# A change to a kernel

A Trainium2 kernel in Tile for eight cores. Each change is traced through the code before it is run; then its result is given, and at the end why.

## The inputs

From the reference program:

~~~python
kernel_name = 'mk_cond_resid_d2_seqx_r4_d364fd'
~~~

The reference program's inputs, by name, type and shape, before any split over the cores:

~~~text
x: bfloat16 [32, 256, 256]
cond_1024: bfloat16 [32, 256]
L0_cond_router_w: bfloat16 [8, 256]
L0_cond_router_t_w: bfloat16 [8, 256]
L0_cond_router_bias: bfloat16 [8]
L0_cond_sw1: bfloat16 [512, 256]
L0_cond_sw3: bfloat16 [512, 256]
L0_cond_sw2: bfloat16 [256, 512]
L0_cond_rw1: bfloat16 [8, 128, 256]
L0_cond_rw2: bfloat16 [8, 256, 128]
L1_cond_Wx: bfloat16 [256, 256]
L1_cond_Wh: bfloat16 [256, 256]
L1_cond_b: bfloat16 [256]
~~~

## The kernel

This version passes the check below.

~~~python
from concourse import mybir
import concourse.bass as bass
from concourse.libnrt import PhysicalAddress
from concourse.masks import make_identity
from concourse.replica_groups import get_dma_mask_from_physical
BF = mybir.dt.bfloat16
F32 = mybir.dt.float32
U32 = mybir.dt.uint32
ACT = mybir.ActivationFunctionType
OP = mybir.AluOpType
AX = mybir.AxisListType
ET = mybir.EngineType
NB, T, C, E = 4, 256, 256, 8
S, L, W = 8, 32, 10
BS = NB * S
NG = L // 4
TOL = 2.0**-7
CHUNKS = [(22, 2), (24, 4), (28, 4), (0, 4), (4, 4), (8, 4), (12, 4), (16, 4), (20, 2)]
NCH = len(CHUNKS)
RUNS = [(c, False) for c in CHUNKS[:3]] + [(c, True) for c in CHUNKS[3:]] + [(c, True) for c in [(22, 2), (24, 4), (28, 2), (30, 1), (31, 1)]]
NR = len(RUNS)
UNITS = [(0, 4), (4, 4), (8, 4), (12, 4), (16, 4), (20, 4), (24, 2), (26, 2), (28, 2), (30, 1), (31, 1)]
NU = len(UNITS)
GORD = [5, 6, 7, 0, 1, 2, 3, 4]
def input_shard_spec():
    r = ("core_a", "core_b", "hbm")
    return {"x": (r, None, None), "cond_1024": (r, None)}
def mask(src, dst):
    return get_dma_mask_from_physical(src.phys, dst.phys)
def kernel(tc, ins, outs):
    nc = tc.nc
    x, cond = ins["x"], ins["cond_1024"]
    out = outs[0]
    with (
        tc.sbuf_pool(name="const", bufs=1) as cp,
        tc.sbuf_pool(name="work", bufs=2) as wp,
        tc.tile_pool(name="dram", bufs=1, space=bass.MemoryType.DRAM) as dp,
    ):
        pid = nc.sync.partition_id()
        xT = cp.tile([128, 2, NB, T], BF, name="xT")
        w1T = cp.tile([128, 2, 512], BF, name="w1T")
        w3T = cp.tile([128, 2, 512], BF, name="w3T")
        r1T = [cp.tile([128, 2, 512], BF, name=f"r1T{q}") for q in range(2)]
        w2T = cp.tile([128, 4, 256], BF, name="w2T")
        r2T = cp.tile([128, 1, 2048], BF, name="r2T")
        r1 = ins["L0_cond_rw1"].rearrange("e h d -> (e h) d")
        nc.sync.dma_start_transpose(out=xT[:].rearrange("p k b t -> p k (b t)"), in_=x.rearrange("b t d -> (b t) d"))
        for q in range(2):
            nc.sync.dma_start_transpose(out=r1T[q][:], in_=r1[q * 512 : (q + 1) * 512, :])
        nc.sync.dma_start_transpose(out=w1T[:], in_=ins["L0_cond_sw1"][:, :])
        nc.sync.dma_start_transpose(out=w3T[:], in_=ins["L0_cond_sw3"][:, :])
        nc.sync.dma_start_transpose(out=w2T[:], in_=ins["L0_cond_sw2"][:, :])
        nc.sync.dma_start_transpose(out=r2T[:], in_=ins["L0_cond_rw2"].rearrange("e d h -> (e d) h"))
        rw = cp.tile([128, 256], BF, name="rw")
        rwT = cp.tile([128, 2, 32], BF, name="rwT")
        rbB = cp.tile([128, E], BF, name="rbB")
        wh = cp.tile([128, 2, 256], BF, name="wh")
        wx = cp.tile([128, 2, 256], BF, name="wx")
        bm = cp.tile([128, 256], BF, name="bm")
        every = cp.tile([128, NG, 8, 256], BF, name="every")
        mine = cp.tile([128, NG, 256], BF, name="mine")
        ones = cp.tile([128, 2 * BS], BF, name="ones")
        warm = cp.tile([128, 512], BF, name="warm")
        flags = cp.tile([128, 8, 1], F32, name="flags")
        gsb = cp.tile([128, 128], BF, name="gsb")
        ident = cp.tile([128, 128], BF, name="ident")
        iota = cp.tile([128, E], F32, name="iota")
        nc.vector.memset(rw[:], 0.0)
        nc.vector.memset(warm[:], 0.5)
        nc.vector.memset(bm[:], 0.0)
        nc.vector.memset(ones[:], 1.0)
        nc.vector.memset(gsb[:], 0.0)
        nc.scalar.dma_start(out=rw[0:8, :], in_=ins["L0_cond_router_w"][:, :])
        nc.scalar.dma_start(out=rw[8:16, :], in_=ins["L0_cond_router_t_w"][:, :])
        nc.scalar.dma_start(out=rw[16:20, :], in_=cond[:, :])
        nc.scalar.dma_start(out=bm[0:1, :], in_=ins["L1_cond_b"][:].unsqueeze(0))
        make_identity(nc, ident[:])
        nc.scalar.dma_start(out=rbB[:], in_=ins["L0_cond_router_bias"][:].unsqueeze(0).broadcast_to([128, E]))
        nc.scalar.preload_act_table_set("gelu_and_others")
        nc.sync.dma_start(out=wx[:], in_=ins["L1_cond_Wx"].rearrange("(k p) m -> p k m", p=128))
        nc.sync.dma_start(out=wh[:], in_=ins["L1_cond_Wh"].rearrange("(k p) m -> p k m", p=128))
        for e in range(E):
            nc.vector.memset(iota[:, e : e + 1], float(e))
        xv = xT[:].rearrange("p k b (s j) -> p k j (b s)", j=L)
        xc = cp.tile([128, 2, L, BS], BF, name="xc")
        x1 = cp.tile([128, 2, L, BS], BF, name="x1")
        hist = cp.tile([128, 2, L, BS], BF, name="hist")
        hm0 = cp.tile([128, 2, NB, S + 1], BF, name="hm0")
        condB = cp.tile([128, 2, 4, NB, S], BF, name="condB")
        gT = cp.tile([128, NG, E, 128], BF, name="gT")
        gd = dp.tile([NG * E, 128], BF, name="gd")
        def cols(t, k, j0, nj):
            return t[:, k, j0 : j0 + nj, :].rearrange("p j q -> p (j q)")
        with (
            tc.psum_pool(name="lps", bufs=4) as lp,
            tc.psum_pool(name="yps", bufs=1) as yp,
            tc.psum_pool(name="ops", bufs=1) as op_,
            tc.psum_pool(name="hps", bufs=1) as hp,
            tc.sbuf_pool(name="deep", bufs=NCH) as dpp,
        ):
            with tc.collective(replica_groups=[list(range(8))], shared_outs=[every[:], flags[:]], sems=NU + 1) as cc:
                cc.wait_entry_barrier(synchronizes=[])
                with tc.manual_schedule(engines={ET.PE, ET.Activation, ET.DVE}):
                    st = {}
                    def l0p():
                        return lp.tile([128, 512], F32, name="l0p", tag="l0p")
                    wm = l0p()
                    def heat(n):
                        for _ in range(n):
                            nc.tensor.matmul(wm[:], warm[:, 0:128], warm[:], start=True, stop=True)
                    heat(7)
                    def xcopy(n):
                        sl = slice(GORD[n] * 4, GORD[n] * 4 + 4)
                        (nc.scalar.copy if n % 2 else nc.vector.tensor_copy)(out=xc[:, :, sl, :], in_=xv[:, :, sl, :])
                    wps = op_.tile([128, 512], BF, name="op")[:, 0:64].rearrange("p (k n) -> p k n", k=2)
                    for k in range(2):
                        nc.tensor.transpose(wps[:, k, :], rw[:, k * 128 : (k + 1) * 128], ident[:, 0:32])
                    heat(2)
                    for n in range(8):
                        xcopy(n)
                    nc.vector.tensor_copy(out=rwT[:], in_=wps)
                    condT = rwT[:, :, 16:20]
                    for k in range(2):
                        nc.vector.tensor_copy(out=condB[:, k], in_=condT[:, k].unsqueeze(1).unsqueeze(3).broadcast_to([128, 4, NB, S]))
                    nc.vector.tensor_copy(out=hm0[:, :, :, 0], in_=condT)
                    def first(c, key, wT, post):
                        j0, nj = CHUNKS[c]
                        n = nj * BS
                        fs = []
                        for m in range(4):
                            for k in range(2):
                                def f(m=m, k=k):
                                    if m == 0 and k == 0:
                                        st[c, key] = l0p()
                                    nc.tensor.matmul(st[c, key][:, m * n : (m + 1) * n], wT[:, k, m * 128 : (m + 1) * 128], cols(xc, k, j0, nj), start=(k == 0), stop=(k == 1))
                                    if m == 3 and k == 1:
                                        post(st[c, key][:, 0 : 4 * n], n)
                                fs.append(f)
                        return fs
                    def fA(c):
                        def post(p, n):
                            tha = wp.tile([128, 512], BF, name="tha")[:, 0 : 4 * n]
                            nc.scalar.activation(tha, p, ACT.Tanh, scale=0.5)
                            u = wp.tile([128, 512], BF, name="u")[:, 0 : 4 * n]
                            nc.vector.scalar_tensor_tensor(u, tha, 1.0, p, OP.add, OP.mult)
                            st[c, "u"] = u
                        return first(c, "A", w1T, post)
                    def fG(c):
                        def post(p, n):
                            v = dpp.tile([128, 512], BF, name="v")[:, 0 : 4 * n]
                            nc.vector.scalar_tensor_tensor(v, st[c, "u"], 1.0 / 6.0, p, OP.mult, OP.mult)
                            st[c, "v"] = v
                        return first(c, "G", w3T, post)
                    def fR(c, q):
                        def post(p, n):
                            ge = dpp.tile([128, 512], BF, name=f"ge{q}")[:, 0 : 4 * n]
                            nc.scalar.activation(ge, p, ACT.Gelu)
                            st[c, "ge", q] = ge
                        return first(c, f"R{q}", r1T[q], post)
                    for f in fR(0, 0) + fR(1, 0):
                        f()
                    lg = yp.tile([128, 2, 128], F32, name="y")[:, 0, 0 : NG * E].rearrange("p (c e) -> p c e", e=E)
                    for k in range(2):
                        nc.tensor.matmul(lg, condB[:, k].rearrange("p j b s -> p (j b s)"), rwT[:, k, 8:16].unsqueeze(1).broadcast_to([128, NG, E]), start=(k == 0), stop=False, skip_group_check=True)
                    for g in GORD:
                        for k in range(2):
                            nc.tensor.matmul(lg[:, g, :], cols(xc, k, g * 4, 4), rwT[:, k, 0:8], start=False, stop=(k == 1), skip_group_check=True)
                    th = cp.tile([128, NG, E], F32, name="rth")
                    nc.scalar.activation(th[:], lg, ACT.Tanh, scale=0.5)
                    s = cp.tile([128, NG, E], F32, name="rs")
                    sel = cp.tile([128, NG, E], F32, name="rsel")
                    mx = cp.tile([128, NG, 8], F32, name="rmx")
                    ix = cp.tile([128, NG, 8], U32, name="rix")
                    fx = cp.tile([128, NG, 2], F32, name="rfx")
                    mk = cp.tile([128, NG, E], F32, name="rmk")
                    mk2 = cp.tile([128, NG, E], F32, name="rmk2")
                    ms = cp.tile([128, NG, E], F32, name="rms")
                    dn = cp.tile([128, NG], F32, name="rdn")
                    cz = cp.tile([128, NG], F32, name="rcz")
                    rc = cp.tile([128, NG], F32, name="rrc")
                    hf = cp.tile([128, NG], F32, name="rhf")
                    gt = cp.tile([128, NG, E], BF, name="rgt")
                    iob = iota[:].unsqueeze(1).broadcast_to([128, NG, E])
                    def seg0():
                        nc.vector.tensor_scalar(s[:], th[:], 0.5, 0.5, OP.mult, OP.add)
                        nc.vector.tensor_tensor(sel[:], s[:], rbB[:].unsqueeze(1).broadcast_to([128, NG, E]), OP.add)
                        for g in range(NG):
                            nc.vector.max(mx[:, g, :], sel[:, g, :])
                    def seg1():
                        for g in range(NG):
                            nc.vector.max_index(ix[:, g, :], mx[:, g, :], sel[:, g, :])
                        nc.vector.tensor_copy(out=fx[:], in_=ix[:, :, 0:2])
                    def seg2():
                        nc.vector.tensor_tensor(mk[:], iob, fx[:, :, 0:1].broadcast_to([128, NG, E]), OP.is_equal)
                        nc.vector.tensor_tensor(mk2[:], iob, fx[:, :, 1:2].broadcast_to([128, NG, E]), OP.is_equal)
                        nc.vector.tensor_tensor(mk[:], mk[:], mk2[:], OP.add)
                        nc.vector.tensor_tensor(ms[:], mk[:], s[:], OP.mult)
                        nc.vector.tensor_reduce(dn[:], ms[:], axis=AX.X, op=OP.add)
                    def seg3():
                        nc.vector.tensor_scalar(cz[:], dn[:], 1e-9, None, OP.is_gt)
                        nc.vector.tensor_scalar(rc[:], dn[:], 1e-9, None, OP.add)
                        nc.vector.reciprocal(rc[:], rc[:])
                        nc.vector.scalar_tensor_tensor(rc[:], rc[:], 1.0 / 3.0, cz[:], OP.mult, OP.mult)
                        nc.vector.tensor_scalar(hf[:], cz[:], -1.0 / 6.0, 1.0 / 6.0, OP.mult, OP.add)
                    def seg4():
                        nc.vector.tensor_tensor(ms[:], ms[:], rc[:].unsqueeze(2).broadcast_to([128, NG, E]), OP.mult)
                        nc.vector.tensor_tensor(mk[:], mk[:], hf[:].unsqueeze(2).broadcast_to([128, NG, E]), OP.mult)
                        nc.vector.tensor_tensor(gt[:], ms[:], mk[:], OP.add)
                    def route():
                        gps = op_.tile([128, 512], BF, name="op")[0:64, 0:128]
                        nc.tensor.transpose(gps, gt[:].rearrange("p c e -> p (c e)"), ident[:])
                        nc.vector.tensor_copy(out=gsb[0:64, :], in_=gps)
                        nc.sync.dma_start(out=gd[:], in_=gsb[0:64, :])
                        for g in GORD[2:] + [5]:
                            nc.sync.dma_start(out=gT[:, g], in_=gd[g * E : (g + 1) * E, :].rearrange("e t -> (e t)").unsqueeze(0).broadcast_to([128, E * 128]))
                    def bcast(c):
                        j0, nj = CHUNKS[c]
                        n = nj * BS
                        g, lo = j0 // 4, (j0 % 4) * BS
                        fs = []
                        for q in range(2):
                            for e in range(4):
                                def f(q=q, e=e):
                                    if e == 0:
                                        st[c, "bc", q] = l0p()
                                    i = g * E + q * 4 + e
                                    nc.tensor.matmul(st[c, "bc", q][:, e * n : (e + 1) * n], ident[:, i : i + 1].broadcast_to([128, 128]), gsb[:, lo : lo + n], start=True, stop=True)
                                fs.append(f)
                        return fs
                    def evac(c):
                        j0, nj = CHUNKS[c]
                        n = nj * BS
                        g, lo = j0 // 4, (j0 % 4) * BS
                        for q in range(2):
                            nc.scalar.copy(out=gT[:, g, q * 4 : q * 4 + 4, lo : lo + n], in_=st.pop((c, "bc", q))[:, 0 : 4 * n].rearrange("p (e t) -> p e t", e=4))
                    def gate(c):
                        j0, nj = CHUNKS[c]
                        n = nj * BS
                        g, lo = j0 // 4, (j0 % 4) * BS
                        for q in range(2):
                            hg = wp.tile([128, 512], BF, name=f"hg{q}")[:, 0 : 4 * n]
                            if (c, "bc", q) in st:
                                nc.vector.tensor_tensor(hg, st[c, "ge", q], st[c, "bc", q][:, 0 : 4 * n], OP.mult)
                            else:
                                nc.vector.tensor_tensor(hg.rearrange("p (e t) -> p e t", e=4), st[c, "ge", q].rearrange("p (e t) -> p e t", e=4), gT[:, g, q * 4 : q * 4 + 4, lo : lo + n], OP.mult)
                            st[c, "hg", q] = hg
                    def sY(c):
                        j0, nj = CHUNKS[c]
                        n = nj * BS
                        fs = []
                        parts = (0, 1, 2) if c < NCH - 1 else (1, 2, 0)
                        for part in parts:
                            for m in range(2):
                                for k in range(4):
                                    def f(part=part, m=m, k=k):
                                        if part == parts[0] and m == 0 and k == 0:
                                            st[c, "y"] = yp.tile([128, 2, 128], F32, name="y") if c < NCH - 1 else l0p()[:, 0:256].rearrange("p (m n) -> p m n", m=2)
                                        y = st[c, "y"]
                                        lo = m * 128
                                        if part == 0:
                                            lhsT, rhs = w2T[:, k, lo : lo + 128], st[c, "v"][:, k * n : (k + 1) * n]
                                        else:
                                            e = (part - 1) * 4 + k
                                            lhsT, rhs = r2T[:, 0, e * 256 + lo : e * 256 + lo + 128], st[c, "hg", part - 1][:, k * n : (k + 1) * n]
                                        nc.tensor.matmul(y[:, m, 0:n], lhsT, rhs, start=(part == parts[0] and m == 0 and k == 0), stop=(part == parts[2] and k == 3), skip_group_check=True)
                                        if part == parts[2] and m == 1 and k == 3:
                                            sl = slice(j0, j0 + nj)
                                            nc.vector.tensor_tensor(x1[:, :, sl, :], y[:, :, 0:n].rearrange("p m (j q) -> p m j q", j=nj), xc[:, :, sl, :], OP.add)
                                    fs.append(f)
                        return fs
                    bank = {}
                    def xw(r, par):
                        j0, nj = RUNS[r][0]
                        ns = len(range(par, nj, 2))
                        p = hp.tile([128, 2, 2, BS], F32, name=f"h{par}", tag=f"h{par}")
                        bank[r, par] = p
                        for m in range(2):
                            ms_ = slice(m * 128, (m + 1) * 128)
                            nc.tensor.matmul(p[:, 0:ns, m, :], bm[:, ms_], ones[:, 0 : ns * BS], start=(m == 0), stop=False, skip_group_check=True)
                            for k in range(2):
                                nc.tensor.matmul(p[:, 0:ns, m, :], wx[:, k, ms_], x1[:, k, j0 + par : j0 + nj : 2, :], start=False, stop=False, skip_group_check=True)
                    prev = [None]
                    def step(r, jj):
                        (j0, nj), main = RUNS[r]
                        j = j0 + jj
                        if jj < 2:
                            xw(r, jj)
                        p = bank[r, jj % 2]
                        if prev[0] is not None:
                            for k in range(2):
                                for m in range(2):
                                    nc.tensor.matmul(p[:, jj // 2, m, :], wh[:, k, m * 128 : (m + 1) * 128], prev[0][:, k], start=False, stop=(k == 1), skip_group_check=True)
                        src = p[:, jj // 2]
                        if main:
                            dst = nxt = hist[:, :, j, :]
                        elif j == L - 1:
                            dst, nxt = hm0[:, :, :, 1 : S + 1], hm0[:, :, :, 0:S]
                            src = src.rearrange("p m (b s) -> p m b s", s=S)
                        else:
                            dst = nxt = wp.tile([128, 2, BS], BF, name="hw")[:]
                        nc.scalar.activation(dst, src, ACT.Tanh)
                        prev[0] = nxt
                    def place(u):
                        j0, nj = UNITS[u]
                        b = j0 // 4
                        lo = (j0 - b * 4) * BS
                        return b, slice(lo, lo + nj * BS)
                    def early_out(u):
                        b, ps = place(u)
                        xh = wp.tile([128, 2, 128], BF, name="xh")
                        sl = slice(b * 4, b * 4 + 4)
                        nc.vector.tensor_tensor(xh[:], x1[:, :, sl, :].rearrange("p m j q -> p m (j q)"), hist[:, :, sl, :].rearrange("p m j q -> p m (j q)"), OP.add)
                        def fin():
                            p = op_.tile([128, 256], F32, name="op")
                            for m in range(2):
                                nc.tensor.matmul(p[:, m * 128 : (m + 1) * 128], xh[:, m], ident[:], start=(m == 0), stop=True, skip_group_check=True)
                            nc.vector.tensor_copy(out=mine[:, b, :], in_=p[:])
                        return fin
                    def late_x1(b):
                        st["o", b] = l0p()[:, 0:256]
                        for m in range(2):
                            nc.tensor.matmul(st["o", b][:, m * 128 : (m + 1) * 128], cols(x1, m, b * 4, 4), ident[:], start=(m == 0), stop=False, skip_group_check=True)
                        if b == NG - 1:
                            st["last"] = l0p()[:, 0:128]
                            nc.tensor.matmul(st["last"][96:128], x1[:, 1, L - 1, :], ident[:], start=True, stop=False, skip_group_check=True)
                    def late_out(u):
                        j0, nj = UNITS[u]
                        b, ps = place(u)
                        for m in range(2):
                            p = st["last"] if u == NU - 1 and m else st["o", b][:, m * 128 : (m + 1) * 128]
                            nc.tensor.matmul(p[ps], cols(hist, m, j0, nj), ident[:], start=False, stop=True, skip_group_check=True)
                        if u < NU - 1:
                            nc.vector.tensor_copy(out=mine[ps, b, :], in_=st["o", b][ps])
                        else:
                            nc.vector.tensor_copy(out=mine[ps, b, 0:128], in_=st["o", b][ps, 0:128])
                            nc.scalar.copy(out=mine[ps, b, 128:256], in_=st["last"][ps])
                    def R(c):
                        return fR(c, 0) + fR(c, 1)
                    pro = [seg0, seg1] + fR(2, 0) + fR(0, 1) + fR(1, 1) + fR(2, 1)
                    pro += fA(0) + [seg2] + fG(0) + R(3) + [seg3, seg4] + R(4) + R(5) + [route] + R(6) + bcast(0) + [lambda: gate(0)]
                    pro += bcast(1) + [lambda: evac(1)] + fA(1) + sY(0) + fG(1) + R(7)
                    for f in pro:
                        f()
                    extra = [fA(c) + fG(c) for c in range(2, NCH - 1)] + [R(NCH - 1), fA(NCH - 1) + fG(NCH - 1)]
                    emitted = 0
                    pend = None
                    for r in range(NR):
                        (j0, nj), main = RUNS[r]
                        items = []
                        if r + 1 < NCH:
                            gate(r + 1)
                            items = extra[r] + sY(r + 1)
                        for jj in range(nj):
                            k = -(-len(items) // (nj - jj))
                            for f in items[:k]:
                                f()
                            items = items[k:]
                            step(r, jj)
                            j = j0 + jj
                            if pend:
                                pend()
                                pend = None
                            if main and emitted < NU and j - 1 >= UNITS[emitted][0] + UNITS[emitted][1] - 1:
                                if UNITS[emitted][0] < 24:
                                    pend = early_out(emitted)
                                else:
                                    late_out(emitted)
                                emitted += 1
                            if main and j in (20, 21):
                                late_x1(j - 14)
                    late_out(NU - 1)
                    assert emitted == NU - 1
                    hb = hist[:, :, L - 1, :].rearrange("p m (b s) -> p m b s", s=S)[:, :, :, 0 : S - 1]
                    dif = cp.tile([128, 2, NB, S - 1], F32, name="dif")
                    okc = cp.tile([128, 1], F32, name="okc")
                    nc.vector.tensor_tensor(dif[:], hb, hm0[:, :, :, 1:S], OP.subtract)
                    nc.vector.tensor_tensor(dif[:], dif[:], dif[:], OP.mult)
                    nc.vector.tensor_scalar(dif[:], dif[:], TOL * TOL, None, OP.is_le)
                    nc.vector.tensor_reduce(okc[:], dif[:].rearrange("p m b s -> p (m b s)"), axis=AX.X, op=OP.min)
                for arm in tc.SwitchCoreId(engines=[ET.Pool], n=128):
                    base = arm.logical - arm.logical % 8
                    rank = arm.logical % 8
                    pas = [None] * 8
                    for k in range(8):
                        cand = PhysicalAddress(arm.pa.node_id, arm.pa.rid, k)
                        pas[cand.to_logical() - base] = cand
                    for u in range(NU):
                        b, ps = place(u)
                        cc.remote_dma(every[ps, b, rank, :], mine[ps, b, :], remote_sem=cc.sems[u], pid=pas[0].pnc, routing_id=pas[0].rid, dma_engine_mask=mask(arm.pa, pas[0]))
                    if rank == 0:
                        n = sum(mask(pas[r], pas[0]).bit_count() for r in range(8))
                        for u in range(NU):
                            b, ps = place(u)
                            cc.wait_inc(cc.sems[u], n, acquire=[every[ps, b]])
                cc.remote_dma_broadcast_einops(flags[:], okc[:], remote_sem=cc.sems[NU], repeat="R p f -> S p R f")
                cc.wait_inc(cc.sems[NU], 16, acquire=[flags[:]])
            ov = out.rearrange("(r b) (s j) d -> j (b s) r d", r=8, j=L)
            def store():
                with tc.If(pid == 0):
                    for u, (j0, nj) in enumerate(UNITS):
                        for jj in range(nj):
                            nc.sync.dma_start(out=ov[j0 + jj], in_=every[(j0 + jj) % 4 * BS : (j0 + jj) % 4 * BS + BS, j0 // 4])
            store()
            okm = cp.tile([128, 1], F32, name="okm")
            okb = cp.tile([128, 1], BF, name="okb")
            bad = cp.tile([1, 1], mybir.dt.int32, name="bad")
            nc.vector.tensor_reduce(okm[:], flags[:].rearrange("p r f -> p (r f)"), axis=AX.X, op=OP.min)
            nc.vector.tensor_copy(out=okb[:], in_=okm[:])
            tot = yp.tile([128, 2, 128], F32, name="y")
            nc.tensor.matmul(tot[0:1, 0, 0:1], okb[:], ones[:, 0:1], start=True, stop=True)
            nc.vector.tensor_scalar(bad[:], tot[0:1, 0, 0:1], 127.5, None, OP.is_lt)
            redo = nc.values_load(bad[0:1, 0:1], min_val=0, max_val=1)
            with tc.If(redo > 0):
                xs = cp.tile([128, 2, T, NB], BF, name="xs")
                hs = cp.tile([128, 2, T, NB], BF, name="hs")
                hc = cp.tile([128, 2, NB], BF, name="hc")
                for m in range(2):
                    nc.vector.tensor_copy(out=xs[:, m].rearrange("p (s j) b -> p s j b", s=S), in_=x1[:, m].rearrange("p j (b s) -> p s j b", s=S))
                nc.vector.tensor_copy(out=hc[:], in_=hm0[:, :, :, 0])
                with tc.For_i(0, T, 8) as t0:
                    for tt in range(8):
                        t = t0 + tt
                        p = hp.tile([128, 2, 2, BS], F32, name=f"h{tt % 2}", tag=f"h{tt % 2}")[:, 0, :, 0:NB]
                        for m in range(2):
                            ms_ = slice(m * 128, (m + 1) * 128)
                            nc.tensor.matmul(p[:, m, :], bm[:, ms_], ones[:, 0:NB], start=(m == 0), stop=False, skip_group_check=True)
                            for k in range(2):
                                nc.tensor.matmul(p[:, m, :], wx[:, k, ms_], xs[:, k, bass.ds(t, 1), :].rearrange("p o b -> p (o b)"), start=False, stop=False, skip_group_check=True)
                            for k in range(2):
                                nc.tensor.matmul(p[:, m, :], wh[:, k, ms_], hc[:, k], start=False, stop=(k == 1), skip_group_check=True)
                        nc.scalar.activation(hc[:], p, ACT.Tanh)
                        nc.vector.tensor_copy(out=hs[:, :, bass.ds(t, 1), :].rearrange("p m o b -> p m (o b)"), in_=hc[:])
                for m in range(2):
                    nc.vector.tensor_copy(out=hist[:, m].rearrange("p j (b s) -> p s j b", s=S), in_=hs[:, m].rearrange("p (s j) b -> p s j b", s=S))
                for b in range(NG):
                    p = op_.tile([128, 256], F32, name="op")
                    for m in range(2):
                        nc.tensor.matmul(p[:, m * 128 : (m + 1) * 128], cols(x1, m, b * 4, 4), ident[:], start=(m == 0), stop=False, skip_group_check=True)
                        nc.tensor.matmul(p[:, m * 128 : (m + 1) * 128], cols(hist, m, b * 4, 4), ident[:], start=False, stop=True, skip_group_check=True)
                    nc.vector.tensor_copy(out=mine[:, b, :], in_=p[:])
                with tc.collective(replica_groups=[list(range(8))], shared_outs=[every[:]], sems=1) as c2:
                    (rs2,) = c2.sems
                    tot_inc = 0
                    for b in range(NG):
                        tot_inc += c2.remote_dma_broadcast_einops(every[:, b], mine[:, b, :], remote_sem=rs2, repeat="R p f -> S p R f")
                    c2.wait_inc(rs2, tot_inc, acquire=[every[:]])
                store()
~~~

## The check

Each version is built for the chip and then run in the instruction-level simulator with its race detector on. The run must end, and the outputs must be finite and agree with the reference within bounds. A version can fail by a data race, a semaphore race, a deadlock, NaN or inf, wrong values, a read of memory that it has not written, or a refusal by the build. The simulator fills memory that was never written with NaN and refuses most reads of bytes that still belong to an earlier tile. Tile gives a tile its slot at its first write; tiles of one tag take their slots in the order in which the code first writes them, while other ready work may be reordered; a deadlock over slots is found when the kernel is built. The race detector takes semaphore waits and drains, with what follows from them, as order. Queue order serves between TensorE's matmuls and transposes, except in the row-tile case below; on another engine it does not order a compute instruction's write after an earlier compute instruction's read, whatever the distance. It also counts as data races, when nothing orders them, two engines on one PSUM bank and 32-partition quadrant, reads included; two matmuls from different row tiles of one tiling mode into one bank and quadrant; and two Pool instructions in which different Q7 cores both read or both write the same 16 partitions, the cores being counted from each operand's start partition. A wait on an engine's compute instruction covers its earlier compute instructions. Most reads of SBUF or PSUM bytes last written under another tensor's name are refused, padding included.

## Change 1, to the kernel above

~~~diff
--- before.py
+++ after.py
@@ -248,7 +248,7 @@
                         j0, nj = CHUNKS[c]
                         n = nj * BS
                         fs = []
-                        parts = (0, 1, 2) if c < NCH - 1 else (1, 2, 0)
+                        parts = (1, 2, 0) if c in (0, NCH - 1) else (0, 1, 2)
                         for part in parts:
                             for m in range(2):
                                 for k in range(4):
@@ -316,28 +316,27 @@
                                 nc.tensor.matmul(p[:, m * 128 : (m + 1) * 128], xh[:, m], ident[:], start=(m == 0), stop=True, skip_group_check=True)
                             nc.vector.tensor_copy(out=mine[:, b, :], in_=p[:])
                         return fin
-                    def late_x1(b):
-                        st["o", b] = l0p()[:, 0:256]
-                        for m in range(2):
-                            nc.tensor.matmul(st["o", b][:, m * 128 : (m + 1) * 128], cols(x1, m, b * 4, 4), ident[:], start=(m == 0), stop=False, skip_group_check=True)
-                        if b == NG - 1:
-                            st["last"] = l0p()[:, 0:128]
-                            nc.tensor.matmul(st["last"][96:128], x1[:, 1, L - 1, :], ident[:], start=True, stop=False, skip_group_check=True)
+                    LATE = [(24, 4, 0, 2), (28, 2, 0, 2), (30, 1, 0, 2), (31, 1, 0, 1), (31, 1, 1, 2)]
+                    def late_x1(i):
+                        j0, nj, m0, m1 = LATE[i]
+                        lo = j0 % 4 * BS
+                        p = st["o", i] = l0p()[:, 0:256] if i < 4 else op_.tile([128, 256], F32, name="op")
+                        for m in range(m0, m1):
+                            nc.tensor.matmul(p[lo : lo + nj * BS, m * 128 : (m + 1) * 128], cols(x1, m, j0, nj), ident[:], start=(m == m0), stop=False, skip_group_check=True)
                     def late_out(u):
                         j0, nj = UNITS[u]
                         b, ps = place(u)
-                        for m in range(2):
-                            p = st["last"] if u == NU - 1 and m else st["o", b][:, m * 128 : (m + 1) * 128]
-                            nc.tensor.matmul(p[ps], cols(hist, m, j0, nj), ident[:], start=False, stop=True, skip_group_check=True)
-                        if u < NU - 1:
-                            nc.vector.tensor_copy(out=mine[ps, b, :], in_=st["o", b][ps])
-                        else:
-                            nc.vector.tensor_copy(out=mine[ps, b, 0:128], in_=st["o", b][ps, 0:128])
-                            nc.scalar.copy(out=mine[ps, b, 128:256], in_=st["last"][ps])
+                        for i, (lj, ln, m0, m1) in enumerate(LATE):
+                            if lj <= j0 < lj + ln:
+                                p = st["o", i]
+                                for m in range(m0, m1):
+                                    nc.tensor.matmul(p[ps, m * 128 : (m + 1) * 128], cols(hist, m, j0, nj), ident[:], start=False, stop=True, skip_group_check=True)
+                                cs = slice(m0 * 128, m1 * 128)
+                                (nc.vector.tensor_copy if m0 == 0 else nc.scalar.copy)(out=mine[ps, b, cs], in_=p[ps, cs])
                     def R(c):
                         return fR(c, 0) + fR(c, 1)
-                    pro = [seg0, seg1] + fR(2, 0) + fR(0, 1) + fR(1, 1) + fR(2, 1)
-                    pro += fA(0) + [seg2] + fG(0) + R(3) + [seg3, seg4] + R(4) + R(5) + [route] + R(6) + bcast(0) + [lambda: gate(0)]
+                    pro = [seg0, seg1, seg2, seg3, seg4] + fR(2, 0) + fR(0, 1) + fR(1, 1) + fR(2, 1)
+                    pro += R(3) + R(4) + R(5) + [route] + R(6) + bcast(0) + [lambda: gate(0)] + fA(0) + fG(0)
                     pro += bcast(1) + [lambda: evac(1)] + fA(1) + sY(0) + fG(1) + R(7)
                     for f in pro:
                         f()
@@ -357,17 +356,17 @@
                             items = items[k:]
                             step(r, jj)
                             j = j0 + jj
-                            if pend:
-                                pend()
+                            if pend and pend[0] <= j:
+                                pend[1]()
                                 pend = None
                             if main and emitted < NU and j - 1 >= UNITS[emitted][0] + UNITS[emitted][1] - 1:
                                 if UNITS[emitted][0] < 24:
-                                    pend = early_out(emitted)
+                                    pend = (j + 2, early_out(emitted))
                                 else:
                                     late_out(emitted)
                                 emitted += 1
-                            if main and j in (20, 21):
-                                late_x1(j - 14)
+                            if main and 20 <= j < 25:
+                                late_x1(j - 20)
                     late_out(NU - 1)
                     assert emitted == NU - 1
                     hb = hist[:, :, L - 1, :].rearrange("p m (b s) -> p m b s", s=S)[:, :, :, 0 : S - 1]
~~~

### Trace

1. The hunks in order.
   - `parts` in `sY`: chunk 0 now runs (1, 2, 0), like chunk 8. Touches the `y` bank and the order of `hg`/`v` reads.
   - `late_x1`/`late_out` are rewritten around the table `LATE`, five entries. Entries 0 to 3 take `l0p` tiles, entry 4 takes an `op` tile from `op_`.
   - `pro`: `seg2`..`seg4` move forward, and `fA(0) + fG(0)` move behind `gate(0)`. Touches the order of DVE work and of tag `l0p`.
   - Run loop: `pend` becomes a pair (due step, function), due at `j + 2`. `late_x1` is called for j = 20..24.

2. `parts` for chunk 0. Is start/stop still consistent? The start goes with `part == parts[0] and m == 0 and k == 0`, the allocation with the same test, and stop and the x1 addition with `parts[2]`. All follow `parts`. The bank is `yp.tile` since `c < NCH - 1`. Part 0 comes last and reads `st[0, "v"]`, written by `fG(0)` before `sY(0)` in `pro`. Parts 1 and 2 read `st[0, "hg", 0/1]`, set by `gate(0)`. One start clears the bank's bits, and the m=1 columns then overwrite on clear bits, as the Trainium skill's PSUM page describes for disjoint columns. Sound.

3. `pro`. Does any moved piece read something not yet made? `seg0`..`seg4` chain on DVE through s, sel, mx, ix, fx, mk, ms, dn, rc, hf, gt in the same relative order. `route` reads gt afterwards and fills gsb, and `bcast(0)` follows it. `gate(0)` needs `st[0,"ge",0]` and `st[0,"ge",1]`, from `fR(0,0)` (before `pro`) and `fR(0,1)`, both earlier. `fA(0)` sets `u` and `fG(0)` uses it next; tag `u` has two buffers.
   Do the four `l0p` slots cycle? Each `first` group's tile is read inside its own `post`. `bcast(0)` holds two, freed by `gate(0)`, before `fA(0)` takes one. `fA(0)`'s tile is freed by its `scalar_tensor_tensor`, emitted at the last matmul. `bcast(1)` holds two until `evac(1)`. At no point does an earlier holder depend on a later writer. This hunk closes.

4. `LATE` shapes. lo = 24 % 4 * 32 = 0 with 128 rows; 28: rows 0:64; 30: lo = 64, rows 64:96; 31: lo = 96, rows 96:128. The stationary operand has nj * 32 columns: 128, 64, 32, 32, matching the output rows. `late_out` for unit (26, 2) gives ps = 64:128 and matches entry 0, since 24 <= 26 < 28. Unit (28, 2) matches entry 1, (30, 1) entry 2, and (31, 1) entries 3 and 4. Entry 4 spans columns 128:256 only, with its own start at m == m0 = 1. The ACT copy and the DVE copy read different banks. Operands are legal: PSUM reads by DVE and ACT into SBUF.

5. Slots for entries 0 to 3. They take `l0p` at j = 20, 21, 22, 23. The last earlier holder is the chunk 8 `y` tile, from `sY(8)` in run r = 7, read by the x1 addition there. `items` is empty from r = 8 on, so nobody else asks for `l0p` in the loop. Four tiles in four slots: no shortage.
   x1 at j = 24..31 comes from chunks 1 and 2, long done.

6. The `op` tag, one buffer: `tc.psum_pool(name="ops", bufs=1)`. Who else writes it from j = 20 on? `early_out`'s `fin` takes `p = op_.tile([128, 256], F32, name="op")` when it is called, and its first write is a PE matmul.
   Main steps by hand, first trip: at j = 4, unit 0 satisfies 3 >= 3, so `pend = (6, ...)`, and `fin` runs at j = 6. Middle: unit 3 (12, 4) is emitted at j = 16 and fires at 18. Unit 4 (16, 4) is emitted at j = 20, fires at 22, and its DVE copy into `mine[:, 4, :]` frees the slot.

7. Unit 5 is (20, 4). Its condition is j - 1 >= 23, so j = 24. `UNITS[5][0] < 24` is 20 < 24, true, so `pend = (26, early_out(5))`. In the same trip, below it, `if main and 20 <= j < 25: late_x1(j - 20)` calls `late_x1(4)`. That takes the `op` tile and writes it at once with the matmul into rows 96:128, columns 128:256.

8. Is entry 4's tile released before `fin` for unit 5? Its remaining accesses are the hist matmul with `start=False` and the `nc.scalar.copy` in `late_out(10)`, as only unit (31, 1) matches `lj = 31`. Unit 10 would need j - 1 >= 31 inside the loop, which never occurs; it is called after the loop as `late_out(NU - 1)`. So the tile lives from j = 24 to past j = 31.

9. At j = 25, 26 <= 25 is false, so `pend` stays. At j = 26, `pend[1]()` runs `fin`, which needs the single `op` slot for a new tile. The slot frees only after the copy in `late_out(10)`. That copy waits on a PE matmul that reads hist at j = 31, emitted on PE after `fin`'s matmuls. The block is `tc.manual_schedule(engines={ET.PE, ET.Activation, ET.DVE})`, so PE stays in code order.
   Could the scheduler give `fin`'s tile the slot first? No: tiles of one tag are first written in code order, and entry 4 is written first. Could another bank serve? lps 4 + yps 1 + ops 1 + two `h` tags = 8 banks, all assigned, and the pool itself has one buffer.
   The wait is circular: `fin`'s matmul waits for the release of entry 4's tile, and that release waits for PE work behind `fin`.

10. Remaining place: `emitted` still reaches 10 before the final `late_out` (unit 6 at j = 26, 7 at 28, 8 at 30, 9 at 31), so the assert holds. `mine` ranges are complete on paper.

11. Weighing. The `parts`, `pro` and `LATE` shape checks close. The one fault found is the `op` slot taken at j = 24 by a tile held to the end, while unit 5's output at j = 26 asks for the same slot. It depends on no timing and should be met when the schedule is built. The forecast is a deadlock over slots.

Verdict before the run: it deadlocks (chance of passing: 3 in 100).

### Result

The version deadlocked.

~~~text
concourse.bass_interp.DeadlockException: Deadlock detected!
Tile op_1382 (needed by I-1383, InstMatmult from kernel.py::316) is waiting for a slot of tag 'op' (without tag= or offset=, a tile's tag is its name) of pool 'ops' (bufs=1); all of that tag's slots are held by op_1363.
If the tiles on a line above must be live at the same time, raise bufs= for their tag or give some of them another tag.
Core 0, ins I-1384, InstMatmult from kernel.py::316 deadlocked waiting for instruction I-1383, InstMatmult from kernel.py::316 to start in instruction I-1384
Core 0, ins I-1385, InstTensorCopy from kernel.py::317 deadlocked waiting for instruction I-1384, InstMatmult from kernel.py::316 to complete in instruction I-1385
Core 0, ins I-1385, InstTensorCopy from kernel.py::317 deadlocked waiting for instruction I-1383, InstMatmult from kernel.py::316 to complete in instruction I-1385
Core 0, ins I-1386, InstMatmult from kernel.py::333 deadlocked waiting for instruction I-1384, InstMatmult from kernel.py::316 to start in instruction I-1386
Core 0, ins I-1387, InstMatmult from kernel.py::333 deadlocked waiting for instruction I-1386, InstMatmult from kernel.py::333 to start in instruction I-1387
Core 0, ins I-1388, InstTensorCopy from kernel.py::335 deadlocked waiting for instruction I-1387, InstMatmult from kernel.py::333 to complete in instruction I-1388
Core 0, ins I-1388, InstTensorCopy from kernel.py::335 deadlocked waiting for instruction I-1386, InstMatmult from kernel.py::333 to complete in instruction I-1388
Core 0, ins I-1388, InstTensorCopy from kernel.py::335 deadlocked waiting for instruction I-1385, InstTensorCopy from kernel.py::317 to start in instruction I-1388
Core 0, ins I-1389, InstMatmult from kernel.py::292 deadlocked waiting for instruction I-1387, InstMatmult from kernel.py::333 to start in instruction I-1389
Core 0, ins I-1390, InstMatmult from kernel.py::292 deadlocked waiting for instruction I-1389, Ins
~~~

## Trying a fix

Step 9 found this fault: `op_1363` is entry 4's tile, taken at j = 24, and `op_1382`, which I-1383 needs, is unit 5's tile in `fin` at j = 26. The repair must let `fin` take and release the slot before `late_x1(4)`.

~~~diff
--- before.py
+++ after.py
@@ -366,6 +366,6 @@
                                     late_out(emitted)
                                 emitted += 1
-                            if main and 20 <= j < 25:
-                                late_x1(j - 20)
+                            if main and (20 <= j < 24 or j == 26):
+                                late_x1(min(j - 20, 4))
                     late_out(NU - 1)
                     assert emitted == NU - 1
~~~

At j = 26 `fin` now takes `op`, its DVE copy releases it, and only then does `late_x1(4)` write entry 4, which nobody reads before the final `late_out`. Entries 0 to 3 keep their trips and the four `l0p` slots. The new PE wait rests only on a copy emitted earlier, so it closes no circle. A second fault in the finer bank split could still show, but start flags, rows and columns recount cleanly. Chance of passing: 90 in 100.

The patched version passed the check.

The run confirms that one `op` slot serves both tiles once `fin` precedes entry 4, and that the rest of the change passes with it; it was not run on a chip. The patch cures the fault. It gives up entry 4's place at j = 24, so its x1 matmul is emitted two steps later. Calling `late_x1(4)` just before `late_out(NU - 1)` would also order the tiles, with less of the early x1 work kept. The "must" in the try is too strict: tag `y` has no user in the run loop after chunk 7's tile, so by the slot rule a tile of that tag could hold entry 4 from j = 24 and leave `op` to `fin`. No run tested a hunk alone.

## Why change 1 failed

The deciding rule is Tile's: a tile needs a free slot of its tag at its first write, and pool `ops` has `bufs=1`. The kernel before the change kept its late tiles in `l0p` (two for `st["o", b]`, one for `st["last"]`), so in the run loop `op` served only `fin`, whose DVE copy released each tile before the next was asked for.

On a chip. The build stops while the instructions are being ordered, so no program exists and nothing reaches a chip.

The trace in hindsight. Steps 7 to 9 decided it and hold. The recount holds too: run r = 7 is (16, 4) and carries `sY(8)`, units 6 to 9 are emitted at j = 26, 28, 30 and 31, and 4 + 1 + 1 + 2 tiles fill the 8 banks. The patched version keeps the `parts` and `pro` edits and the `LATE` table and passes, which settles the doubts about them for the check, taken together. No second fault showed.

To carry over. When a change moves a long-lived PSUM tile into a tag with one buffer that has another user, list that tag's first writes and last reads in code order. If a request falls after the held tile's first write and before its last read, ask what that read still waits for. It is a deadlock when the read, directly or through other instructions, waits for work that stands behind the request on an engine kept in code order. If everything the read waits for, the work ahead of it on an engine kept in code order included, stands before the request, and no access to the held tile comes later than that read, the slot is released and the request goes on.
